# A change to a kernel

A Trainium2 kernel in raw Bass. Each change is traced through the code before it is run; then its result is given, and at the end why.

## The inputs

The reference program's inputs, by name, type and shape:

~~~text
x: float32 [6250, 512]
src: int32 [106250]
dst: int32 [106250]
L0_gnn_W: float32 [512, 512]
L0_gnn_b: float32 [512]
L0_gnn_gamma: float32 [512]
L0_gnn_beta: float32 [512]
L0_ffn_gate_w: float32 [16, 512]
L0_ffn_re_w1: float32 [16, 512, 256]
L0_ffn_re_b1: float32 [16, 256]
L0_ffn_re_w2: float32 [16, 256, 512]
L0_ffn_re_b2: float32 [16, 512]
L0_ffn_se_w1: float32 [2, 512, 256]
L0_ffn_se_b1: float32 [2, 256]
L0_ffn_se_w2: float32 [2, 256, 512]
L0_ffn_se_b2: float32 [2, 512]
~~~

## The kernel

This version passes the check below. Parts that the changes do not touch are left out, as marked.

~~~python
from contextlib import ExitStack
import concourse.bass as bass
from concourse import mybir
F32 = mybir.dt.float32
F16 = mybir.dt.float16
I32 = mybir.dt.int32
ALU = mybir.AluOpType
ACT = mybir.ActivationFunctionType
AX = mybir.AxisListType
P = 128
N = 6250
D = 512
KD = D // P
T = -(-N // P)
NP = T * P
# ... lines 16 to 18 left out
RING = 16
PACK = 2
LAG_PACKS = 3
LAG = (LAG_PACKS + 1) * PACK
CPART, CBLK = 128, 7
# ... lines 24 to 28 left out
YS = 1024.0
EPS = 1e-5
HID = 256
KH = HID // P
EXPERTS = 16
SHARED = 2
NE = EXPERTS + SHARED
TOP = 4
# ... lines 37 to 54 stand in the diff
        def ps(name, shape, dt):
            return ctx.enter_context(nc.psum_tensor(name, shape, dt))
        def sem(name):
            return ctx.enter_context(nc.semaphore(name))
        big = sb("big", [P, T * D], F32)
        x_all = big[:, :].rearrange("p (t d) -> p t d", d=D)
# ... lines 61 to 70 left out
        arena = sb("arena", [P, RING * 2 * D], F16)
# ... lines 72 to 93 left out
        ident = sb("ident", [P, P], F32)
        upper16 = sb("upper16", [P, P], F16)
        ones16 = sb("ones16", [P, P], F16)
        ident16 = sb("ident16", [P, P], F16)
# ... lines 98 to 115 left out
        sel_flat = sel[:, :, :].rearrange("p k n -> p (k n)")
# ... lines 117 to 127 left out
        wex_f = sb("wex_f", [P, 8], F32)
        wex_s = sb("wex_s", [P, 8], I32)
        scl = wex_s[:, :].bitcast(F32)
        scale_w1, scale_w2, scale_h, unscale_1, unscale_2 = (scl[:, i:i + 1] for i in range(5))
        b1c = sb("b1c", [P, NE * KH], F32)
# ... lines 133 to 135 left out
        gate = sb("gate", [P, KD, EXPERTS], F32)
# ... lines 137 to 140 left out
        ve2 = sb("ve2", [P, 2], F32)
        r2 = sb("r2", [P, 2], F32)
# ... lines 143 to 151 stand in the diff
            for shape, dt in specs:
                size = 1
                for q in shape:
                    size *= q
                width = size if dt == F16 else 2 * size
                v = base[:, at:at + width]
                if dt != F16:
                    v = v.bitcast(dt)
                if len(shape) > 1:
                    names = "abcd"[:len(shape)]
                    v = v.rearrange("p (" + " ".join(names) + ") -> p " + " ".join(names), **dict(zip(names, shape)))
                out_views.append(v)
# ... lines 164 to 188 stand in the diff
        s_wused = sem("s_wused")
        s_wlo = sem("s_wlo")
# ... lines 191 to 205 left out
        s_x1 = sem("s_x1")
# ... lines 207 to 209 left out
        s_xn = sem("s_xn")
# ... lines 211 to 219 left out
        s_bc = sem("s_bc")
# ... lines 221 to 229 left out
        s_tok = sem("s_tok")
        s_b2 = sem("s_b2")
# ... lines 232 to 238 stand in the diff
        s_l1 = sem("s_l1")
        s_g = sem("s_g")
        s_hlo = sem("s_hlo")
        s_l2 = sem("s_l2")
        s_y = sem("s_y")
        s_bst0 = sem("s_bst0")
        s_bst1 = sem("s_bst1")
        s_btab = sem("s_btab")
# ... lines 247 to 254 left out
        s_wraw, s_wst, s_xr, s_x1st, s_xnst = [s_wraw0, s_wraw1], [s_wst0, s_wst1], [s_xr0, s_xr1], [s_x1st0, s_x1st1], [s_xnst0, s_xnst1]
        s_wl, s_bst, s_yk, s_fl, s_ost = [s_wl0, s_wl1], [s_bst0, s_bst1], [s_yk0, s_yk1], [s_fl0, s_fl1], [s_ost0, s_ost1]
# ... lines 257 to 261 left out
        s_fd = sem("s_fd")
# ... lines 263 to 301 left out
        s_go = sem("s_go")
        block = ctx.enter_context(nc.Block())
        @block.sync
        def _(sp):
# ... lines 306 to 322 left out
            sp.sem_inc(s_ytab, 1)
            sp.dma_start(b1c[:, :], b1_cols).then_inc(s_b1, 16)
            sp.dma_start(gate[:, :, :], gate_t.rearrange("(k p) e -> p k e", p=P)).then_inc(s_gate, 16)
            def load_raw(e, j):
                sp.dma_start(wraw[:, j, 0, :].rearrange("p (k n) -> p k n", k=KD), w1[bass.ds(e, 1)].rearrange("e (k p) n -> p (e k) n", p=P)).then_inc(s_wraw[j], 16)
                sp.dma_start(wraw[:, j, 1, :].rearrange("p (k n) -> p k n", k=KH), w2[bass.ds(e, 1)].rearrange("e (k p) n -> p (e k) n", p=P)).then_inc(s_wraw[j], 16)
# ... lines 329 to 334 left out
            for j in range(2):
                sp.wait_ge(s_wused, NE + j - 1)
                load_raw(j, j)
            with sp.Fori(0, NE // 2 - 1) as i:
# ... lines 339 to 342 left out
            for j in range(2):
                sp.wait_ge(s_wlo, NE - 1 + j)
# ... lines 345 to 355 stand in the diff
                for j in range(2):
                    sp.wait_ge(s_u, 2 * h + j - 1)
                    sp.dma_start(xr[:, j, :], xt(x, 2 * h + j)).then_inc(s_xr[j], 16)
                    store_rows(2 * h + j - 2, j)
            sp.wait_ge(s_u, T - 2)
            sp.dma_start(xr[:, 0, :], xt(x, T - 1)).then_inc(s_xr[0], 16)
            for t in range(T - 3, T):
                store_rows(t, t % 2)
            for j in range(2):
                sp.wait_ge(s_x1st[j], 16 * ((T + 1 - j) // 2))
                sp.wait_ge(s_xnst[j], 16 * ((T + 1 - j) // 2))
# ... lines 367 to 398 stand in the diff
        def _(pool):
            n = [0]
            def link(ins):
                n[0] += 1
                ins.then_inc(s_pool, 1)
                pool.wait_ge(s_pool, n[0])
            pool.iota(iota_rep[:, :, :], [[1, P], [0, OH]], base=0, channel_multiplier=0,
                      allow_small_or_imprecise_dtypes=True).then_inc(s_const, 1)
            pool.iota(iota16[:, :], [[1, P]], base=0, channel_multiplier=0,
                      allow_small_or_imprecise_dtypes=True).then_inc(s_const, 1)
            pool.iota(iota_t[:, :], [[1, T]], base=0, channel_multiplier=0,
                      allow_small_or_imprecise_dtypes=True).then_inc(s_const, 1)
            pool.iota(tbase[:, :], [[P, T]], base=0, channel_multiplier=0,
                      allow_small_or_imprecise_dtypes=True).then_inc(s_const, 1)
            pool.iota(chunk_id[:, :], [[CPART, CBLK]], base=0, channel_multiplier=1,
                      allow_small_or_imprecise_dtypes=True).then_inc(s_const, 1)
# ... lines 415 to 419 left out
            pool.affine_select(out=ident[:, :], in_=ones[:, :], pattern=[[-1, P]], compare_op=ALU.is_equal,
                               fill=0.0, base=0, channel_multiplier=1).then_inc(s_const, 1)
# ... lines 422 to 434 left out
            pool.sem_inc(s_landed, CPAD)
            def gathers(g, first):
                for q in range(RING // PACK):
                    pool.wait_ge(s_sel, CPAD + g * RING + (q + 1) * PACK)
                    pool.sem_inc(s_go, 1)
                    for k in range(q * PACK, (q + 1) * PACK):
                        pool.indirect_dma_start(rows[:, k, :], None, ytab, bass.IndirectOffsetOnAxis(ap=idx[:, k:k + 1], axis=0)).then_inc(s_gather[q], 16)
                    if q >= LAG_PACKS or not first:
                        pool.wait_ge(s_gather[(q - LAG_PACKS) % (RING // PACK)], (g + 1 if q >= LAG_PACKS else g) * 16 * PACK)
                        pool.sem_inc(s_landed, PACK)
            gathers(0, True)
            with pool.Fori(1, groups) as g:
                gathers(g, False)
            for q in range(RING // PACK - LAG_PACKS, RING // PACK):
                pool.wait_ge(s_gather[q], groups * 16 * PACK)
# ... lines 450 to 503 stand in the diff
                    pool.sem_inc(s_go, 1)
                pool.tensor_copy(idx4[:, j, :], slot_i[:, bass.ds(t, 1), :].rearrange("p a k -> p (a k)")).then_inc(s_i4, 1)
                pool.wait_ge(s_i4, t + 1)
                pool.sem_inc(s_go, 1)
                for k in range(TOP):
                    pool.indirect_dma_start(yk[:, j, k, :], None, btab, bass.IndirectOffsetOnAxis(ap=idx4[:, j, k:k + 1], axis=0)).then_inc(s_yk[j], 16)
# ... lines 510 to 516 left out
        def _(dve):
            n = [0]
            def link(ins):
                n[0] += 1
                ins.then_inc(s_cdve, 1)
                dve.wait_ge(s_cdve, n[0])
# ... lines 523 to 682 left out
            link(nc.vector.tensor_tensor(bn_b[:, :], hmv[:, :, 0], bn_a[:, :], ALU.mult))
            link(nc.vector.tensor_tensor(bn_b[:, :], bcol[:, 2, :], bn_b[:, :], ALU.subtract))
            link(nc.vector.tensor_scalar(c1[:, :], rstd[:, :], 1.0, None, ALU.add))
            link(nc.vector.scalar_tensor_tensor(c2[:, :], mv[:, :, 0], -1.0, rstd[:, :], ALU.mult, ALU.mult))
            dve.sem_inc(s_bn, 1)
            dve.sem_inc(s_hmv, 1)
            def residual(t, j, steady):
# ... lines 690 to 696 stand in the diff
                nc.vector.tensor_tensor(x1[:, j, :], bank[j][:, :], x1[:, j, :], ALU.add).then_inc(s_x1, 1)
                dve.wait_ge(s_x1, t + 1)
                nc.vector.bn_stats(st2[:, j, :], x1[:, j, :]).then_inc(s_st2, 1)
                dve.wait_ge(s_st2, t + 1)
                dve.sem_inc(s_go, 1)
                nc.vector.bn_aggr(mv2[:, j, :], st2[:, j, :]).then_inc(s_mv2, 1)
                dve.wait_ge(s_mv2, t + 1)
                nc.vector.tensor_scalar(ve2[:, j:j + 1], mv2[:, j, 1:2], EPS, None, ALU.add).then_inc(s_ve2, 1)
# ... lines 705 to 729 stand in the diff
            full = [P, T, EXPERTS]
            over = lambda a: a.unsqueeze(2).to_broadcast(full)
            dve.wait_ge(s_lgc, T)
            dve.wait_ge(s_bc, 5)
            link(V.tensor_reduce(vec_a[:, 0, :], logits, AX.X, ALU.max))
            V.tensor_tensor(probs, logits, over(vec_a[:, 0, :]), ALU.subtract).then_inc(s_sub, 1)
# ... lines 736 to 749 left out
            V.tensor_tensor(vec_a, top_v, top_v[:, 0:1, :].to_broadcast([P, TOP, T]), ALU.subtract).then_inc(s_topv, 1)
            dve.wait_ge(s_rank, 1)
            HG = T * EXPERTS // 2
# ... lines 753 to 769 left out
            while step < EXPERTS:
                link(V.tensor_copy(b_e[:, 0:step], a_e[:, 0:step]))
                link(V.tensor_tensor(b_e[:, step:], a_e[:, step:], a_e[:, 0:EXPERTS - step], ALU.add))
# ... lines 773 to 783 stand in the diff
            for k in range(TOP):
                link(V.tensor_tensor(tmp_a, hot[:, k], rank_s, ALU.mult))
                link(V.tensor_reduce(r_f[:, :, k], tmp_a, AX.X, ALU.add))
            link(V.tensor_copy(slot_i, r_f))
            ti = tmp_b.rearrange("p t e -> p (t e)")[:, 0:T * TOP].bitcast(I32).rearrange("p (t k) -> p t k", k=TOP)
# ... lines 789 to 798 left out
            def places(t, wait):
                for k in range(TOP):
                    j = k % 2
                    if wait or k >= 2:
                        dve.wait_ge(s_inv, t * TOP + k - 1)
                    nc.vector.tensor_scalar(oh_r[:, j, :], iota16[:, :], r_f[:, bass.ds(t, 1), k:k + 1].rearrange("p a k -> p (a k)"), None, ALU.is_equal)
                    bcol_tk = b_f[:, bass.ds(t, 1), k:k + 1].rearrange("p a k -> p (a k)")
                    nc.vector.tensor_scalar(oh_b[:, j, 0, :], iota_b, bcol_tk, pcol[:, 0:1], ALU.is_equal, ALU.mult)
                    nc.vector.tensor_scalar(oh_b[:, j, 1, :], iota_b, bcol_tk, iota_t[:, bass.ds(t, 1)], ALU.is_equal, ALU.mult).then_inc(s_ohr, 1)
            places(0, False)
# ... lines 809 to 828 stand in the diff
                    if m == 0 and wait:
                        dve.wait_ge(s_l2, b)
                    nc.vector.tensor_scalar(hh[:, m, :], g_s[:, m, :], scale_h, None, ALU.mult).then_inc(s_hhi, 1)
# ... lines 832 to 872 stand in the diff
            def rows_hi(g, k):
                t = g * GRP + k
                nc.scalar.activation(z[:, k, :], x_all[:, bass.ds(t, 1), :].rearrange("p a d -> p (a d)"), ACT.Identity, bias=ybi[:, bass.ds(t, 1)],
                                     scale=ysc[:, bass.ds(t, 1)]).then_inc(s_z, 1)
                act.wait_ge(s_z, t + 1)
                nc.scalar.activation(yrow[:, k, 0:D], z[:, k, :], ACT.Copy).then_inc(s_yhi, 1)
# ... lines 879 to 889 left out
            def finish_tile(t, par, more=True):
# ... lines 891 to 893 left out
                nc.scalar.activation(agg_s[:, :], agg_b[par][:, :], ACT.Copy, scale=dinv_ys[:, bass.ds(t, 1)]).then_inc(s_aggs, 1)
                act.wait_ge(s_at, t + 2)
                nc.scalar.activation(agg_ts[:, :, :], at_ps[:, :, :], ACT.Copy).then_inc(s_ats, 1)
# ... lines 897 to 907 left out
            def gelu_tile(t, j, steady):
                if steady:
                    act.wait_ge(s_t1, t - 1)
                for m in range(KD):
                    last = nc.scalar.activation(g_tile[:, j, m, :], h_t[:, m, bass.ds(t * P, P)], ACT.Gelu, bias=bn_b[:, m:m + 1], scale=bn_a[:, m:m + 1])
                last.then_inc(s_gelu, 1)
            def norm_row(t, j, steady):
# ... lines 915 to 922 stand in the diff
                    act.wait_ge(s_lg, t - 1)
                nc.scalar.activation(x_ts[:, j], cut(2 + j, KD), ACT.Copy).then_inc(s_xT, 1)
# ... lines 925 to 944 left out
            act.wait_ge(s_sub, 1)
# ... lines 946 to 972 stand in the diff
            nc.tensor.matmul(deg_ps[:, 0:T], ones[0:1, 0:P], ones[0:1, 0:T], start=True, stop=False)
            with pe.Fori(0, NB // 2) as i:
                for k in range(2):
                    pe.wait_ge(s_oh, 4 * i + 2 * k + 2)
                    for c in range(OH):
                        mm = nc.tensor.matmul(deg_ps[:, 0:T], oh_l[:, k, :, c], oh_h[:, k, :, c], start=False, stop=False)
                    mm.then_inc(s_ohused, 1)
            nc.tensor.matmul(deg_ps[:, 0:T], zero16[:, 0:P], zero16[:, 0:T], start=False, stop=True).then_inc(s_deg, 1)
            pe.wait_ge(s_rng, 1)
            for a in range(2):
                mm = nc.tensor.transpose(rt_ps[0:T, a * CPART:(a + 1) * CPART], rng[:, a, :], ident[0:CPART, 0:CPART])
            mm.then_inc(s_rt, 1)
# ... lines 985 to 992 left out
            pe.sem_inc(s_agg, 1)
            pe.sem_inc(s_consumed, RING + CPAD)
# ... lines 995 to 1012 left out
            def turn(t):
                pe.wait_ge(s_aggs, t + 3)
                for k in range(KD):
                    mm = nc.tensor.transpose(at_ps[:, k, :], agg_s[:, k * P:(k + 1) * P], ident[:, :])
                mm.then_inc(s_at, 1)
# ... lines 1018 to 1056 left out
            def gate_logits(t, j, steady):
# ... lines 1058 to 1060 left out
                for m in range(KD):
                    mm = nc.tensor.matmul(bank[4 + j][:, 0:EXPERTS], x_ts[:, j, m, :], gate[:, m, :], start=(m == 0), stop=(m == KD - 1))
# ... lines 1063 to 1085 left out
            HG = T * EXPERTS // 2
            for h in range(2):
                nc.tensor.matmul(bank[h][:, 0:HG], upper16[:, :], mflat[:, h * HG:(h + 1) * HG], start=True, stop=True)
                mm = nc.tensor.matmul(bank[2 + h][:, 0:HG], ones16[:, :], mflat[:, h * HG:(h + 1) * HG], start=True, stop=True)
            mm.then_inc(s_rank, 1)
            nc.tensor.matmul(bank[4][:, 0:2 * RB], zero16[:, 0:P], zero16[:, 0:2 * RB], start=True, stop=False)
            with pe.Fori(0, T) as t:
                for k in range(TOP):
# ... lines 1094 to 1118 stand in the diff
                    for q in range(2):
# ... lines 1120 to 1137 stand in the diff
    from concourse.bass_utils import run_bass_kernel_spmd
    nc = bacc.Bacc("TRN2", target_bir_lowering=False, num_devices=1)
    edges = CPAD * P - EDGES
    dst_rows = np.pad(np.asarray(dst), (0, edges), constant_values=NP).reshape(CPAD, P)
    src_rows = np.pad(np.asarray(src), (0, edges)).reshape(CPAD, P)
    laid = {
        "x": np.pad(np.asarray(x), ((0, NP - N), (0, 0))),
# ... lines 1145 to 1164 left out
~~~

## The check

Each version is built for the chip and then run in the instruction-level simulator with its race detector on. The run must end, and the outputs must be finite and agree with the reference within bounds. A version can fail by a data race, a semaphore race, a deadlock, NaN or inf, wrong values, a read of memory that it has not written, or a refusal by the build. The simulator fills memory that was never written with NaN and refuses most reads of bytes that still belong to an earlier tile.

## Change 1, to the kernel above

~~~diff
--- before.py
+++ after.py
@@ -37,18 +37,18 @@
 SB = 2 * P
 ROUTED_SB = (NP * TOP + EXPERTS * SB) // SB
 SHARED_SB = -(-NP // SB)
-NSB = ROUTED_SB + SHARED * SHARED_SB
 RB = 2 * ROUTED_SB
+UNITS = SHARED * KH
 WL = KD * HID
 MAX_FROM, SPLIT_FROM = 2, 29
-assert NSB % 2 == 0 and KH * D == WL and 2 * (SPLIT_FROM - (MAX_FROM + NE + 1)) > LAG and SPLIT_FROM + NE <= T
+assert ROUTED_SB % 2 == 0 and SHARED == 2 and EXPERTS % 2 == 0 and T == 2 * SHARED_SB - 1 and SHARED_SB % 2 == 1 and KH * D == WL and 2 * (SPLIT_FROM - (MAX_FROM + NE + 1)) > LAG and SPLIT_FROM + NE <= T
 assert CPAD >= CHUNKS + RING - 1 and NB % 2 == 0 and T == GRP * GRP
 def gnn_ffn(nc, x, src_cols, dst_cols, dst_rows, w_t, b_cols, gamma_cols, beta_cols, gate_t, w1, b1_cols, w2, b2, out):
     ytab = nc.dram_tensor("ytab", [NP, 2 * D], F16, kind="Internal").ap()
     x1tab = nc.dram_tensor("x1tab", [NP, D], F32, kind="Internal").ap()
-    xntab = nc.dram_tensor("xntab", [NP, D], F32, kind="Internal").ap()
+    xntab = nc.dram_tensor("xntab", [NP, 2 * D], F16, kind="Internal").ap()
     wtab = nc.dram_tensor("wtab", [NE, P, 4 * WL], F16, kind="Internal").ap()
-    btab = nc.dram_tensor("btab", [NSB * SB, D], F32, kind="Internal").ap()
+    btab = nc.dram_tensor("btab", [ROUTED_SB * SB, D], F32, kind="Internal").ap()
     with ExitStack() as ctx:
         def sb(name, shape, dt):
             return ctx.enter_context(nc.sbuf_tensor(name, shape, dt))
@@ -143,9 +143,9 @@
         nb2 = sb("nb2", [P, 2], F32)
         idx4 = sb("idx4", [P, 2, TOP], I32)
         idx2 = sb("idx2", [P, 2, 2], I32)
-        start_f = sb("start_f", [1, NE + 1], F32)
-        start_i = sb("start_i", [1, NE + 1], I32)
-        eb_i = sb("eb_i", [1, NSB], I32)
+        start_f = sb("start_f", [1, EXPERTS + 1], F32)
+        start_i = sb("start_i", [1, EXPERTS + 1], I32)
+        eb_i = sb("eb_i", [1, ROUTED_SB], I32)
         big16 = big[:, :].bitcast(F16)
         def views(base, specs):
             at, out_views = 0, []
@@ -164,25 +164,30 @@
                 at += width
             return out_views
         logits, wk, slot_i, tok_i = views(wraw[:, :, :, :].rearrange("p a b n -> p (a b n)").bitcast(F16), [
-            ((T, EXPERTS), F32), ((T, TOP), F32), ((T, TOP), I32), ((2 * NSB + 2,), I32)])
+            ((T, EXPERTS), F32), ((T, TOP), F32), ((T, TOP), I32), ((2 * ROUTED_SB + 2,), I32)])
         xr, x1, xn, x_ts, g_tile = views(arena, [((2, D), F32)] * 3 + [((2, KD, P), F32)] * 2)
+        xn_row, b2s = views(arena[:, 12288:], [((2, 2 * D), F16), ((SHARED, D), F32)])
+        x1b = sel_flat.bitcast(F32).rearrange("p (a d) -> p a d", a=2)
         G = (T, EXPERTS)
         (probs, hot, tmp_a, tmp_b, cum_a, cum_b, rank_s, mask16, rev16, top_v, vec_a, vec_b, r_f, b_f, tval,
          oh_r, oh_b, iota_b, pcol, ebt, iota_sb) = views(big16, [
             (G, F32), ((TOP,) + G, F32), (G, F32), (G, F32), (G, F32), (G, F32), (G, F32), (G, F16), (G, F32), ((TOP, T), F32),
             ((TOP, T), F32), ((TOP, T), F32), ((T, TOP), F32), ((T, TOP), F32), ((T,), F32),
-            ((2, P), F16), ((2, 2, RB), F16), ((RB,), F16), ((2,), F32), ((NSB, NE), F32), ((NSB,), F32)])
+            ((2, P), F16), ((2, 2, RB), F16), ((RB,), F16), ((2,), F32), ((ROUTED_SB, EXPERTS), F32), ((ROUTED_SB,), F32)])
         (tot_e, pre_e, pre_e2, blk_e) = views(arena[:, 10240:], [((EXPERTS,), F32), ((EXPERTS,), F32), ((EXPERTS,), F32), ((EXPERTS,), I32)])
-        tok_f = views(arena[:, 11264:], [((2 * NSB + 2,), F32)])[0]
-        wsb, b2r, xg, xh, xl, g_s, hh, hl, y_s = views(big16, [
-            ((2, 4 * WL), F16), ((NE, D), F32), ((2, D), F32), ((2, KD, P), F16), ((2, KD, P), F16),
-            ((KH, SB), F32), ((KH, SB), F16), ((KH, SB), F16), ((2, 2, D), F32)])
-        yk, x1r, sh_r, acc = views(big16, [((2, TOP, D), F32), ((2, D), F32), ((2, SHARED, D), F32), ((2, D), F32)])
+        tok_f = views(arena[:, 11264:], [((2 * ROUTED_SB + 2,), F32)])[0]
+        wsb, b2r, xg, x_hl, g_s, hh, hl, y_s, xs = views(big16, [
+            ((2, 4 * WL), F16), ((EXPERTS, D), F32), ((2, 2 * D), F16), ((2, 2, KD, P), F16),
+            ((KH, SB), F32), ((KH, SB), F16), ((KH, SB), F16), ((2, 2, D), F32), ((2, 2, 2 * D), F16)])
+        yk, x1r, acc, gs_s, hhs, hls = views(arena, [
+            ((2, TOP, D), F32), ((2, D), F32), ((2, D), F32), ((UNITS, SB), F32), ((UNITS, SB), F16), ((UNITS, SB), F16)])
+        half_unscale = wex_f[:, 5:6]
         bank = [ps(f"bank{i}", [P, 512], F32) for i in range(8)]
         deg_ps, rt_ps = bank[0], bank[1]
         agg_b = [bank[2], bank[3]]
         def cut(b, k, w=P):
             return bank[b][:, 0:k * w].rearrange("p (k n) -> p k n", k=k)
+        turned = [bank[q][:, :].bitcast(F16).rearrange("p (u k n) -> p u k n", u=2, k=KD) for q in range(2)]
         at_ps, ht_ps, wm_ps = cut(4, KD), cut(5, KD), cut(6, 3)
         s_wraw0 = sem("s_wraw0")
         s_wraw1 = sem("s_wraw1")
@@ -232,7 +237,21 @@
         s_wl0 = sem("s_wl0")
         s_wl1 = sem("s_wl1")
         s_ig = sem("s_ig")
-        s_xg = sem("s_xg")
+        s_xg = [sem(f"s_xg{q}") for q in range(2)]
+        s_b2s = sem("s_b2s")
+        s_x1b = sem("s_x1b")
+        s_xnh = sem("s_xnh")
+        s_xnl = sem("s_xnl")
+        s_xs = [sem(f"s_xs{w}") for w in range(2)]
+        s_st = sem("s_st")
+        s_sxh = sem("s_sxh")
+        s_sxl = sem("s_sxl")
+        s_sl1 = sem("s_sl1")
+        s_sg = sem("s_sg")
+        s_shh = sem("s_shh")
+        s_shl = sem("s_shl")
+        s_sl2 = sem("s_sl2")
+        s_base = sem("s_base")
         s_t = sem("s_t")
         s_xhi = sem("s_xhi")
         s_xlo = sem("s_xlo")
@@ -345,11 +364,12 @@
                 sp.dma_start(wtab[NE - 2 + j], wspl[:, j, :]).then_inc(s_wst[j], 16)
             sp.wait_ge(s_hmv, 1)
             xt = lambda tab, t: tab[bass.ds(t * P, P), :]
+            sp.dma_start(b2s, b2[EXPERTS:NE].unsqueeze(0).to_broadcast([P, SHARED, D])).then_inc(s_b2s, 16)
             def store_rows(t, j):
-                sp.wait_ge(s_x1, t + 1)
-                sp.dma_start(xt(x1tab, t), x1[:, j, :]).then_inc(s_x1st[j], 16)
-                sp.wait_ge(s_xn, t + 1)
-                sp.dma_start(xt(xntab, t), xn[:, j, :]).then_inc(s_xnst[j], 16)
+                sp.wait_ge(s_x1b, t + 1)
+                sp.dma_start(xt(x1tab, t), x1b[:, j, :]).then_inc(s_x1st[j], 16)
+                sp.wait_ge(s_xnl, t + 1)
+                sp.dma_start(xt(xntab, t), xn_row[:, j, :]).then_inc(s_xnst[j], 16)
             for t in range(2):
                 sp.dma_start(xr[:, t, :], xt(x, t)).then_inc(s_xr[t], 16)
             with sp.Fori(1, T // 2) as h:
@@ -367,32 +387,39 @@
                 sp.wait_ge(s_wst[j], 16 * (NE // 2))
             sp.sem_inc(s_atab, 1)
             sp.wait_ge(s_tok, 1)
-            sp.dma_start(b2r[:, :, :], b2.unsqueeze(0).to_broadcast([P, NE, D])).then_inc(s_b2, 16)
+            sp.dma_start(b2r[:, :, :], b2[0:EXPERTS].unsqueeze(0).to_broadcast([P, EXPERTS, D])).then_inc(s_b2, 16)
             for j in range(2):
                 sp.dma_start(wsb[:, j, :], wtab[j]).then_inc(s_wl[j], 16)
+            def load_xs(s, w, nq):
+                sp.dma_start(xs[:, w, 0:nq, :], xntab[bass.ds(s * SB, nq * P), :].rearrange("(q p) d -> p q d", q=nq)).then_inc(s_xs[w], 16)
+            def load_x1(t, q):
+                sp.dma_start(x1r[:, q, :], xt(x1tab, t)).then_inc(s_fl[q], 16)
+            for w in range(2):
+                load_xs(w, w, 2)
+                load_x1(w, w)
             with sp.Fori(1, NE // 2) as i:
                 for j in range(2):
-                    done = sp.value_load(start_i[0:1, bass.ds(2 * i + j - 1, 1)], min_val=1, max_val=NSB)
+                    done = sp.value_load(start_i[0:1, bass.ds(2 * i + j - 1, 1)], min_val=1, max_val=ROUTED_SB)
                     sp.wait_ge(s_l2, done)
                     sp.dma_start(wsb[:, j, :], wtab[bass.ds(2 * i + j, 1)].rearrange("e p n -> p (e n)")).then_inc(s_wl[j], 16)
-            sp.wait_ge(s_btab, 1)
-            def load_f(t, j):
-                sp.dma_start(x1r[:, j, :], xt(x1tab, t)).then_inc(s_fl[j], 16)
-                for q in range(SHARED):
-                    sp.dma_start(sh_r[:, j, q, :], btab[bass.ds((ROUTED_SB + q * SHARED_SB) * SB + t * P, P), :]).then_inc(s_fl[j], 16)
-            def store_f(t, j):
+            def store_out(t, q):
                 sp.wait_ge(s_acc, t + 1)
-                sp.dma_start(xt(out, t), acc[:, j, :]).then_inc(s_ost[j], 16)
-            for t in range(2):
-                load_f(t, t)
-            with sp.Fori(1, T // 2) as h:
-                for j in range(2):
-                    store_f(2 * h + j - 2, j)
-                    load_f(2 * h + j, j)
-            store_f(T - 3, 0)
-            load_f(T - 1, 0)
-            store_f(T - 2, 1)
-            store_f(T - 1, 0)
+                sp.dma_start(xt(out, t), acc[:, q, :]).then_inc(s_ost[q], 16)
+            def refill(s, w, xs_nq, x1_nq):
+                if xs_nq:
+                    sp.wait_ge(s_st, 2 * s)
+                    load_xs(s + 1, w, xs_nq)
+                for q in range(x1_nq):
+                    sp.wait_ge(s_base, 2 * s + q + 1)
+                    load_x1(2 * s + q, q)
+                for q in range(2):
+                    store_out(2 * s - 2 + q, q)
+            with sp.Fori(1, SHARED_SB // 2) as h:
+                for j in range(2):
+                    refill(2 * h + j - 1, j, 2, 2)
+            refill(SHARED_SB - 2, 0, 1, 2)
+            refill(SHARED_SB - 1, 1, 0, 1)
+            store_out(T - 1, 0)
             for j in range(2):
                 sp.wait_ge(s_ost[j], 16 * ((T + 1 - j) // 2))
         @block.gpsimd
@@ -450,54 +477,61 @@
                 pool.sem_inc(s_landed, PACK)
             pool.wait_ge(s_bnv, 1)
             pool.tensor_tensor(bn_a[:, :], bn_v[:, :], mhalf[:, 0:KD], ALU.pow).then_inc(s_bnr, 1)
-            def rstd2(t, j):
+            def rstd2(t, j, steady):
                 pool.wait_ge(s_ve2, t + 1)
                 pool.sem_inc(s_go, 1)
                 pool.tensor_tensor(r2[:, j:j + 1], ve2[:, j:j + 1], mhalf[:, 0:1], ALU.pow).then_inc(s_r2, 1)
+                if steady:
+                    pool.wait_ge(s_x1st[j], 8 * (t - j))
+                    pool.sem_inc(s_go, 1)
+                pool.tensor_tensor(x1b[:, j, :], x1[:, j, :], b2s[:, 0, :], ALU.add).then_inc(s_x1b, 1)
+            pool.wait_ge(s_b2s, 16)
+            link(pool.tensor_tensor(b2s[:, 0, :], b2s[:, 0, :], b2s[:, 1, :], ALU.add))
+            link(pool.tensor_scalar(b2s[:, 0, :], b2s[:, 0, :], 1.0 / SHARED, None, ALU.mult))
             for t in range(2):
-                rstd2(t, t)
+                rstd2(t, t, False)
             with pool.Fori(1, T // 2) as h:
                 for j in range(2):
                     pool.wait_ge(s_nb2, 2 * h + j - 1)
                     pool.sem_inc(s_go, 1)
                     pool.wait_ge(s_xn, 2 * h + j - 1)
                     pool.sem_inc(s_go, 1)
-                    rstd2(2 * h + j, j)
+                    rstd2(2 * h + j, j, True)
             pool.wait_ge(s_xn, T - 2)
-            rstd2(T - 1, 0)
+            rstd2(T - 1, 0, True)
             pool.wait_ge(s_lgc, T)
             pool.iota(rev16, [[0, T], [-1, EXPERTS]], base=EXPERTS, channel_multiplier=0, allow_small_or_imprecise_dtypes=True).then_inc(s_bc, 1)
             pool.iota(iota_b, [[1, RB]], base=0, channel_multiplier=0, allow_small_or_imprecise_dtypes=True).then_inc(s_bc, 1)
             pool.iota(pcol, [[0, 2]], base=0, channel_multiplier=1, allow_small_or_imprecise_dtypes=True).then_inc(s_bc, 1)
-            pool.iota(iota_sb, [[1, NSB]], base=0, channel_multiplier=0, allow_small_or_imprecise_dtypes=True).then_inc(s_bc, 1)
-            pool.iota(tok_f, [[P, 2 * NSB + 2]], base=-RB * P, channel_multiplier=1, allow_small_or_imprecise_dtypes=True).then_inc(s_bc, 1)
+            pool.iota(iota_sb, [[1, ROUTED_SB]], base=0, channel_multiplier=0, allow_small_or_imprecise_dtypes=True).then_inc(s_bc, 1)
+            pool.iota(tok_f, [[P, RB + 2]], base=-RB * P, channel_multiplier=1, allow_small_or_imprecise_dtypes=True).then_inc(s_bc, 1)
             pool.wait_ge(s_tok, 1)
             pool.wait_ge(s_atab, 1)
             def gather(b, j, wait):
                 pool.tensor_copy(idx2[:, j, :], tok_i[:, bass.ds(2 * b, 2)]).then_inc(s_ig, 1)
                 pool.wait_ge(s_ig, b + 1)
                 pool.sem_inc(s_go, 1)
-                if wait:
-                    pool.wait_ge(s_t, b)
-                    pool.sem_inc(s_go, 1)
                 for q in range(2):
-                    pool.indirect_dma_start(xg[:, q, :], None, xntab, bass.IndirectOffsetOnAxis(ap=idx2[:, j, q:q + 1], axis=0)).then_inc(s_xg, 16)
+                    if wait:
+                        pool.wait_ge(s_t, 2 * b + q - 1)
+                        pool.sem_inc(s_go, 1)
+                    pool.indirect_dma_start(xg[:, q, :], None, xntab, bass.IndirectOffsetOnAxis(ap=idx2[:, j, q:q + 1], axis=0)).then_inc(s_xg[q], 16)
             def store_y(b, j):
                 pool.wait_ge(s_y, 2 * b + 4)
                 pool.sem_inc(s_go, 1)
                 pool.dma_start(btab[bass.ds(b * SB, SB), :].rearrange("(q p) d -> p q d", q=2), y_s[:, j, :, :]).then_inc(s_bst[j], 16)
             gather(0, 0, False)
             gather(1, 1, True)
-            with pool.Fori(1, NSB // 2) as h:
+            with pool.Fori(1, ROUTED_SB // 2) as h:
                 for j in range(2):
                     gather(2 * h + j, j, True)
                     store_y(2 * h + j - 2, j)
-            gather(NSB, 0, True)
-            store_y(NSB - 2, 0)
-            store_y(NSB - 1, 1)
+            gather(ROUTED_SB, 0, True)
+            store_y(ROUTED_SB - 2, 0)
+            store_y(ROUTED_SB - 1, 1)
             for j in range(2):
-                pool.wait_ge(s_bst[j], 16 * (NSB // 2))
-            pool.sem_inc(s_btab, 1)
+                pool.wait_ge(s_bst[j], 16 * (ROUTED_SB // 2))
+            pool.sem_inc(s_go, 1)
             def gather4(t, j, wait):
                 if wait:
                     pool.wait_ge(s_acc, t - 1)
@@ -690,7 +724,7 @@
                 dve.wait_ge(s_xr[j], 8 * (t - j) + 16)
                 if steady:
                     dve.wait_ge(s_xn, t - 1)
-                    dve.wait_ge(s_x1st[j], 8 * (t - j))
+                    dve.wait_ge(s_x1b, t - 1)
                 nc.vector.tensor_scalar(x1[:, j, :], xr[:, j, :], c1[:, bass.ds(t, 1)], c2[:, bass.ds(t, 1)], ALU.mult, ALU.add).then_inc(s_u, 1)
                 dve.wait_ge(s_u, t + 1)
                 dve.wait_ge(s_t1, t + 1)
@@ -705,25 +739,34 @@
             def shift(t, j):
                 dve.wait_ge(s_r2, t + 1)
                 nc.vector.scalar_tensor_tensor(nb2[:, j:j + 1], mv2[:, j, 0:1], -1.0, r2[:, j:j + 1], ALU.mult, ALU.mult).then_inc(s_nb2, 1)
+            def low_row(t, j):
+                dve.wait_ge(s_xnh, t + 1)
+                nc.vector.scalar_tensor_tensor(xn_row[:, j, D:2 * D], xn[:, j, :], YS, xn_row[:, j, 0:D], ALU.mult, ALU.subtract).then_inc(s_xnl, 1)
             def keep_logits(t, j):
                 dve.wait_ge(s_lg, t + 1)
                 nc.vector.tensor_copy(logits[:, bass.ds(t, 1), :], bank[4 + j][:, 0:EXPERTS].unsqueeze(1)).then_inc(s_lgc, 1)
             residual(0, 0, False)
             shift(0, 0)
             residual(1, 1, False)
+            low_row(0, 0)
             shift(1, 1)
             residual(2, 0, True)
+            low_row(1, 1)
             shift(2, 0)
             residual(3, 1, True)
+            keep_logits(0, 0)
+            low_row(2, 0)
             shift(3, 1)
-            keep_logits(0, 0)
             with dve.Fori(2, T // 2) as h:
                 for j in range(2):
                     residual(2 * h + j, j, True)
                     keep_logits(2 * h + j - 3, 1 - j)
+                    low_row(2 * h + j - 1, 1 - j)
                     shift(2 * h + j, j)
             residual(T - 1, 0, True)
+            low_row(T - 2, 1)
             shift(T - 1, 0)
+            low_row(T - 1, 0)
             for t in range(T - 4, T):
                 keep_logits(t, t % 2)
             V = nc.vector
@@ -773,11 +816,10 @@
                 a_e, b_e, step = b_e, a_e, 2 * step
             link(V.tensor_tensor(b_e, a_e, tot_e, ALU.subtract))
             link(V.tensor_copy(start_f[:, 0:EXPERTS], b_e[0:1, :]))
-            for q in range(SHARED + 1):
-                link(V.memset(start_f[:, EXPERTS + q:EXPERTS + q + 1], float(ROUTED_SB + q * SHARED_SB)))
+            link(V.memset(start_f[:, EXPERTS:EXPERTS + 1], float(ROUTED_SB)))
             link(V.tensor_copy(start_i[:, :], start_f[:, :]))
-            link(V.tensor_tensor(ebt[0:1], iota_sb[0:1, :].unsqueeze(2).to_broadcast([1, NSB, NE]),
-                                 start_f[:, 0:NE].unsqueeze(1).to_broadcast([1, NSB, NE]), ALU.is_ge))
+            link(V.tensor_tensor(ebt[0:1], iota_sb[0:1, :].unsqueeze(2).to_broadcast([1, ROUTED_SB, EXPERTS]),
+                                 start_f[:, 0:EXPERTS].unsqueeze(1).to_broadcast([1, ROUTED_SB, EXPERTS]), ALU.is_ge))
             link(V.tensor_reduce(iota_sb[0:1, :], ebt[0:1], AX.X, ALU.add))
             link(V.tensor_scalar(eb_i[:, :], iota_sb[0:1, :], 1.0, None, ALU.subtract))
             link(V.scalar_tensor_tensor(rank_s, b_e.unsqueeze(1).to_broadcast(full), float(SB), rank_s, ALU.mult, ALU.add))
@@ -809,20 +851,17 @@
             with dve.Fori(1, T) as t:
                 places(t, True)
             dve.wait_ge(s_inv, T * TOP + 1)
-            for q in range(SHARED):
-                a0 = 2 * (ROUTED_SB + q * SHARED_SB)
-                if q:
-                    link(V.tensor_scalar(tok_f[:, a0:a0 + 2 * SHARED_SB + 2], tok_f[:, a0:a0 + 2 * SHARED_SB + 2], -2.0 * SHARED_SB * P, None, ALU.add))
             link(V.tensor_scalar(tok_f, tok_f, 0.0, float(NP - 1), ALU.max, ALU.min))
             link(V.tensor_copy(tok_f[:, 0:RB], bank[4][:, 0:RB]))
             link(V.scalar_tensor_tensor(tok_f[:, 0:RB], bank[4][:, RB:2 * RB], float(P), tok_f[:, 0:RB], ALU.mult, ALU.add))
             link(V.tensor_copy(tok_i, tok_f))
             dve.sem_inc(s_tok, 1)
             def low_x(b):
-                dve.wait_ge(s_xhi, 2 * b + 2)
                 for q in range(2):
-                    last = nc.vector.scalar_tensor_tensor(xl[:, q], cut(q, KD), YS, xh[:, q], ALU.mult, ALU.subtract)
-                last.then_inc(s_xlo, 1)
+                    dve.wait_ge(s_t, 2 * b + q + 1)
+                    if q == 0:
+                        dve.wait_ge(s_l1, KH * b + 1)
+                    nc.vector.tensor_copy(x_hl[:, q, 1], turned[q][:, 1]).then_inc(s_xlo, 1)
             def hidden(b, wait):
                 for m in range(KH):
                     dve.wait_ge(s_g, 2 * b + m + 3)
@@ -832,41 +871,68 @@
                     dve.wait_ge(s_hhi, 2 * b + m + 1)
                     nc.vector.scalar_tensor_tensor(hl[:, m, :], g_s[:, m, :], scale_h, hh[:, m, :], ALU.mult, ALU.subtract).then_inc(s_hlo, 1)
             def results(b, j, wait):
-                e = dve.value_load(eb_i[0:1, bass.ds(b, 1)], min_val=0, max_val=NE - 1)
+                e = dve.value_load(eb_i[0:1, bass.ds(b, 1)], min_val=0, max_val=EXPERTS - 1)
                 dve.wait_ge(s_l2, b + 1)
                 if wait:
                     dve.wait_ge(s_bst[j], 8 * (b - j))
                 for q in range(2):
                     nc.vector.scalar_tensor_tensor(y_s[:, j, q, :].unsqueeze(1), bank[4 + q][:, :].unsqueeze(1), unscale_2, b2r[:, bass.ds(e, 1), :], ALU.mult, ALU.add).then_inc(s_y, 1)
             dve.wait_ge(s_b2, 16)
+            dve.sem_inc(s_l1, 1)
+            link(V.tensor_scalar(half_unscale, unscale_2, 1.0 / SHARED, None, ALU.mult))
             low_x(0)
             for b in range(2):
                 hidden(b, b > 0)
                 low_x(b + 1)
                 results(b, b, False)
-            with dve.Fori(1, NSB // 2) as h:
+            with dve.Fori(1, ROUTED_SB // 2) as h:
                 for j in range(2):
                     hidden(2 * h + j, True)
                     low_x(2 * h + j + 1)
                     results(2 * h + j, j, True)
-            def combine(t, j, wait):
-                dve.wait_ge(s_fl[j], 24 * (t - j) + 48)
-                if wait:
-                    dve.wait_ge(s_ost[j], 8 * (t - j))
-                V.tensor_tensor(acc[:, j, :], sh_r[:, j, 0, :], sh_r[:, j, 1, :], ALU.add).then_inc(s_fd, 1)
-                dve.wait_ge(s_fd, 5 * t + 1)
-                V.scalar_tensor_tensor(acc[:, j, :], acc[:, j, :], 1.0 / SHARED, x1r[:, j, :], ALU.mult, ALU.add).then_inc(s_fd, 1)
-                dve.wait_ge(s_yk[j], 32 * (t - j) + 64)
+            def low_s(s, nq):
+                for q in range(nq):
+                    dve.wait_ge(s_st, 2 * s + q + 1)
+                    nc.vector.tensor_copy(x_hl[:, q, 1], turned[q][:, 1]).then_inc(s_sxl, 1)
+            def hidden_s(s, units, nq):
+                for u in units:
+                    dve.wait_ge(s_sg, UNITS * s + u + 3)
+                    nc.vector.tensor_scalar(hhs[:, u, 0:nq * P], gs_s[:, u, 0:nq * P], scale_h, None, ALU.mult).then_inc(s_shh, 1)
+                    dve.wait_ge(s_shh, UNITS * s + u + 1)
+                    nc.vector.scalar_tensor_tensor(hls[:, u, 0:nq * P], gs_s[:, u, 0:nq * P], scale_h, hhs[:, u, 0:nq * P], ALU.mult, ALU.subtract).then_inc(s_shl, 1)
+            def base(s, nq, wait):
+                dve.wait_ge(s_sl2, s + 1)
+                for q in range(nq):
+                    dve.wait_ge(s_fl[q], 16 * s + 16)
+                    if wait:
+                        dve.wait_ge(s_ost[q], 16 * s)
+                    V.scalar_tensor_tensor(acc[:, q, :], bank[4 + q][:, :], half_unscale, x1r[:, q, :], ALU.mult, ALU.add).then_inc(s_base, 1)
+            def choices(s, q):
+                t = 2 * s + q
+                dve.wait_ge(s_yk[q], 64 * s + 64)
+                dve.wait_ge(s_base, t + 3)
                 for k in range(TOP):
-                    dve.wait_ge(s_fd, 5 * t + k + 2)
-                    V.scalar_tensor_tensor(acc[:, j, :], yk[:, j, k, :], wk[:, bass.ds(t, 1), k:k + 1].rearrange("p a k -> p (a k)"), acc[:, j, :],
+                    if k:
+                        dve.wait_ge(s_fd, (TOP - 1) * t + k)
+                    V.scalar_tensor_tensor(acc[:, q, :], yk[:, q, k, :], wk[:, bass.ds(t, 1), k:k + 1].rearrange("p a k -> p (a k)"), acc[:, q, :],
                                            ALU.mult, ALU.add).then_inc(s_fd if k < TOP - 1 else s_acc, 1)
-            for t in range(2):
-                combine(t, t, False)
-            with dve.Fori(1, T // 2) as h:
-                for j in range(2):
-                    combine(2 * h + j, j, True)
-            combine(T - 1, 0, True)
+            def step_s(s, nq, next_nq, wait):
+                base(s - 1, 2, wait)
+                choices(s - 1, 0)
+                hidden_s(s, range(0, KH), nq)
+                choices(s - 1, 1)
+                hidden_s(s, range(KH, UNITS), nq)
+                low_s(s + 1, next_nq)
+            low_s(0, 2)
+            hidden_s(0, range(UNITS), 2)
+            low_s(1, 2)
+            step_s(1, 2, 2, False)
+            with dve.Fori(2, SHARED_SB - 2) as s:
+                step_s(s, 2, 2, True)
+            step_s(SHARED_SB - 2, 2, 1, True)
+            step_s(SHARED_SB - 1, 1, 0, True)
+            base(SHARED_SB - 1, 1, True)
+            choices(SHARED_SB - 1, 0)
         @block.scalar
         def _(act):
             act.wait_ge(s_ysc, 1)
@@ -915,8 +981,12 @@
                 act.wait_ge(s_nb2, t + 1)
                 if steady:
                     act.wait_ge(s_t2, t - 1)
+                    act.wait_ge(s_xnl, t - 1)
+                nc.scalar.activation(xn[:, j, :], x1[:, j, :], ACT.Identity, bias=nb2[:, j:j + 1], scale=r2[:, j:j + 1]).then_inc(s_xn, 1)
+                if steady:
                     act.wait_ge(s_xnst[j], 8 * (t - j))
-                nc.scalar.activation(xn[:, j, :], x1[:, j, :], ACT.Identity, bias=nb2[:, j:j + 1], scale=r2[:, j:j + 1]).then_inc(s_xn, 1)
+                act.wait_ge(s_xn, t + 1)
+                nc.scalar.activation(xn_row[:, j, 0:D], xn[:, j, :], ACT.Copy, scale=YS).then_inc(s_xnh, 1)
             def keep_turned(t, j, steady):
                 act.wait_ge(s_t2, t + 1)
                 if steady:
@@ -946,27 +1016,44 @@
             nc.scalar.activation(probs, probs, ACT.Exp).then_inc(s_exp, 1)
             act.wait_ge(s_topv, 1)
             nc.scalar.activation(vec_a, vec_a, ACT.Exp).then_inc(s_exp2, 1)
-            def high_x(b, wait):
-                act.wait_ge(s_t, b + 1)
-                if wait:
-                    act.wait_ge(s_l1, 2 * b)
+            def high_x(b):
                 for q in range(2):
-                    nc.scalar.activation(xh[:, q], cut(q, KD), ACT.Copy, scale=YS).then_inc(s_xhi, 1)
+                    act.wait_ge(s_t, 2 * b + q + 1)
+                    if q == 0:
+                        act.wait_ge(s_l1, KH * b + 1)
+                    nc.scalar.activation(x_hl[:, q, 0], turned[q][:, 0], ACT.Copy).then_inc(s_xhi, 1)
             def gelu(b, wait):
-                e = act.value_load(eb_i[0:1, bass.ds(b, 1)], min_val=0, max_val=NE - 1)
+                e = act.value_load(eb_i[0:1, bass.ds(b, 1)], min_val=0, max_val=EXPERTS - 1)
                 for m in range(KH):
-                    act.wait_ge(s_l1, 2 * b + m + 1)
+                    act.wait_ge(s_l1, 2 * b + m + 2)
                     if wait:
                         act.wait_ge(s_hlo, 2 * b + m - 1)
                     nc.scalar.activation(g_s[:, m, :], bank[2 + m][:, 0:SB], ACT.Gelu, bias=b1c[:, bass.ds(e * KH + m, 1)], scale=unscale_1).then_inc(s_g, 1)
             act.sem_inc(s_g, 2)
             act.wait_ge(s_tok, 1)
-            high_x(0, False)
+            high_x(0)
             gelu(0, False)
-            high_x(1, True)
-            with act.Fori(1, NSB) as b:
+            high_x(1)
+            with act.Fori(1, ROUTED_SB) as b:
                 gelu(b, True)
-                high_x(b + 1, True)
+                high_x(b + 1)
+            def high_s(s, nq):
+                for q in range(nq):
+                    act.wait_ge(s_st, 2 * s + q + 1)
+                    nc.scalar.activation(x_hl[:, q, 0], turned[q][:, 0], ACT.Copy).then_inc(s_sxh, 1)
+            def gelu_s(s, nq):
+                for u in range(UNITS):
+                    act.wait_ge(s_sl1, UNITS * s + u + 1)
+                    nc.scalar.activation(gs_s[:, u, 0:nq * P], bank[2 + u % 2][:, 0:nq * P], ACT.Gelu,
+                                         bias=b1c[:, EXPERTS * KH + u:EXPERTS * KH + u + 1], scale=unscale_1).then_inc(s_sg, 1)
+            act.sem_inc(s_sg, 2)
+            high_s(0, 2)
+            with act.Fori(0, SHARED_SB - 2) as s:
+                gelu_s(s, 2)
+                high_s(s + 1, 2)
+            gelu_s(SHARED_SB - 2, 2)
+            high_s(SHARED_SB - 1, 1)
+            gelu_s(SHARED_SB - 1, 1)
         @block.tensor
         def _(pe):
             pe.wait_ge(s_const, 13)
@@ -1094,25 +1181,31 @@
                     pe.wait_ge(s_ohr, t * TOP + k + 1)
                     nc.tensor.matmul(bank[4][:, 0:2 * RB], oh_r[:, k % 2, :], oh_b[:, k % 2].rearrange("p a b -> p (a b)"), start=False, stop=False).then_inc(s_inv, 1)
             nc.tensor.matmul(bank[4][:, 0:2 * RB], zero16[:, 0:P], zero16[:, 0:2 * RB], start=False, stop=True).then_inc(s_inv, 1)
-            def turn_rows(b):
-                pe.wait_ge(s_xg, 32 * b + 32)
-                for q in range(2):
+            def turn(dst, src):
+                for u in range(2):
                     for m in range(KD):
-                        mm = nc.tensor.transpose(bank[q][:, m * P:(m + 1) * P], xg[:, q, m * P:(m + 1) * P], ident[:, :])
-                mm.then_inc(s_t, 1)
+                        mm = nc.tensor.transpose(dst[:, u, m, :], src[:, u * D + m * P:u * D + (m + 1) * P], ident16[:, :])
+                return mm
+            def turn_rows(b, q):
+                pe.wait_ge(s_xg[q], 16 * b + 16)
+                turn(turned[q], xg[:, q, :]).then_inc(s_t, 1)
+            def halves(w):
+                return (wsb[:, w, 0:2 * WL].rearrange("p (s k n) -> p s k n", s=2, k=KD),
+                        wsb[:, w, 2 * WL:4 * WL].rearrange("p (s k n) -> p s k n", s=2, k=KH))
+            def first_layer(o, w1_parts, m, nq):
+                for k in range(KD):
+                    for u, v in ((0, 0), (0, 1), (1, 0)):
+                        mm = nc.tensor.matmul(o, w1_parts[:, u, k, m * P:(m + 1) * P], x_hl[:, 0:nq, v, k, :], start=(k == 0 and u == 0 and v == 0),
+                                              stop=(k == KD - 1 and u == 1))
+                return mm
             def superblock(b, w):
-                W1 = wsb[:, w, 0:2 * WL].rearrange("p (s k n) -> p s k n", s=2, k=KD)
-                W2 = wsb[:, w, 2 * WL:4 * WL].rearrange("p (s k n) -> p s k n", s=2, k=KH)
-                pe.wait_ge(s_xlo, b + 1)
+                W1, W2 = halves(w)
+                pe.wait_ge(s_xhi, 2 * b + 2)
+                pe.wait_ge(s_xlo, 2 * b + 2)
                 for m in range(KH):
                     pe.wait_ge(s_g, 2 * b + m + 1)
-                    o = bank[2 + m][:, 0:SB].rearrange("p (q n) -> p q n", q=2)
-                    for k in range(KD):
-                        for u, v in ((0, xh), (0, xl), (1, xh)):
-                            mm = nc.tensor.matmul(o, W1[:, u, k, m * P:(m + 1) * P], v[:, :, k, :], start=(k == 0 and u == 0 and v is xh),
-                                                  stop=(k == KD - 1 and u == 1))
-                    mm.then_inc(s_l1, 1)
-                turn_rows(b + 1)
+                    first_layer(bank[2 + m][:, 0:SB].rearrange("p (q n) -> p q n", q=2), W1, m, 2).then_inc(s_l1, 1)
+                turn_rows(b + 1, 0)
                 pe.wait_ge(s_y, 2 * b + 2)
                 for m in range(KH):
                     pe.wait_ge(s_hlo, 2 * b + m + 1)
@@ -1120,18 +1213,59 @@
                         for u, v in ((0, hh), (0, hl), (1, hh)):
                             mm = nc.tensor.matmul(bank[4 + q][:, :], v[:, m, q * P:(q + 1) * P], W2[:, u, m, :], start=(m == 0 and u == 0 and v is hh),
                                                   stop=(m == KH - 1 and u == 1))
+                    if m == 0:
+                        turn_rows(b + 1, 1)
                 mm.then_inc(s_l2, 1)
             pe.wait_ge(s_tok, 1)
             pe.sem_inc(s_y, 2)
-            turn_rows(0)
-            with pe.Fori(0, NE // 2) as i:
+            for q in range(2):
+                turn_rows(0, q)
+            with pe.Fori(0, EXPERTS // 2) as i:
                 for w in range(2):
                     pe.wait_ge(s_wl[w], 16 * i + 16)
                     pe.sem_inc(s_go, 1)
-                    b_from = pe.value_load(start_i[0:1, bass.ds(2 * i + w, 1)], min_val=0, max_val=NSB)
-                    b_to = pe.value_load(start_i[0:1, bass.ds(2 * i + w + 1, 1)], min_val=1, max_val=NSB)
+                    b_from = pe.value_load(start_i[0:1, bass.ds(2 * i + w, 1)], min_val=0, max_val=ROUTED_SB)
+                    b_to = pe.value_load(start_i[0:1, bass.ds(2 * i + w + 1, 1)], min_val=1, max_val=ROUTED_SB)
                     with pe.Fori(b_from, b_to) as b:
                         superblock(b, w)
+            def turn_s(s, w, q):
+                pe.wait_ge(s_xs[w], 8 * (s - w) + 16)
+                turn(turned[q], xs[:, w, q, :]).then_inc(s_st, 1)
+            def shared_block(s, w, nq, next_nq):
+                pe.wait_ge(s_sxh, 2 * s + nq)
+                pe.wait_ge(s_sxl, 2 * s + nq)
+                for u in range(UNITS):
+                    pe.wait_ge(s_sg, UNITS * s + u + 1)
+                    o = bank[2 + u % 2][:, 0:nq * P].rearrange("p (q n) -> p q n", q=nq)
+                    first_layer(o, halves(u // KH)[0], u % KH, nq).then_inc(s_sl1, 1)
+                if next_nq:
+                    turn_s(s + 1, 1 - w, 0)
+                pe.wait_ge(s_base, 2 * s + 2)
+                for u in range(UNITS):
+                    W2 = halves(u // KH)[1]
+                    pe.wait_ge(s_shl, UNITS * s + u + 1)
+                    for q in range(nq):
+                        for part, v in ((0, hhs), (0, hls), (1, hhs)):
+                            mm = nc.tensor.matmul(bank[4 + q][:, :], v[:, u, q * P:(q + 1) * P], W2[:, part, u % KH, :], start=(u == 0 and part == 0 and v is hhs),
+                                                  stop=(u == UNITS - 1 and part == 1))
+                    if u == 1 and next_nq == 2:
+                        turn_s(s + 1, 1 - w, 1)
+                mm.then_inc(s_sl2, 1)
+            pe.wait_ge(s_xhi, 2 * ROUTED_SB + 2)
+            pe.wait_ge(s_xlo, 2 * ROUTED_SB + 2)
+            pe.wait_ge(s_g, KH * ROUTED_SB + 2)
+            pe.wait_ge(s_y, 2 * ROUTED_SB + 2)
+            for w in range(2):
+                pe.wait_ge(s_wl[w], 16 * (NE // 2))
+            pe.sem_inc(s_base, 2)
+            for q in range(2):
+                turn_s(0, 0, q)
+            with pe.Fori(0, SHARED_SB // 2 - 1) as h:
+                for w in range(2):
+                    shared_block(2 * h + w, w, 2, 2)
+            shared_block(SHARED_SB - 3, 0, 2, 2)
+            shared_block(SHARED_SB - 2, 1, 2, 1)
+            shared_block(SHARED_SB - 1, 0, 1, 0)
 def kernel(x, src, dst, L0_gnn_W, L0_gnn_b, L0_gnn_gamma, L0_gnn_beta, L0_ffn_gate_w, L0_ffn_re_w1, L0_ffn_re_b1, L0_ffn_re_w2, L0_ffn_re_b2, L0_ffn_se_w1, L0_ffn_se_b1, L0_ffn_se_w2, L0_ffn_se_b2):
     import numpy as np
     import concourse.bacc as bacc
~~~

### Trace

1. The hunks, in order.
 - Constants: NSB goes, UNITS=4 comes. `xntab` becomes [NP, 2D] F16 and `btab` shrinks to ROUTED_SB*SB rows.
 - `start_f`, `start_i`, `eb_i` shrink.
 - Views: `xn_row` and `b2s` at arena 12288, `x1b` over `sel`, `x_hl` and `xs` in `big16`, `yk`, `x1r`, `acc`, `gs_s`, `hhs`, `hls` in the arena, and `turned` as F16 views of banks 0 and 1.
 - Semaphores `s_xg[q]`, `s_xs[w]`, `s_st`, `s_base` and others are new.
 - SP: stores `x1b` and `xn_row`, loads `xs` and `x1r`, and has a new `refill` loop.
 - Pool: bias mean, `x1b`, per-q gathers.
 - DVE: `low_row`, new `low_x`, shared blocks, `base`, `choices`.
 - ACT: `xn_row` high half, `high_x`, `gelu_s`, `high_s`.
 - PE: F16 `turn`, `first_layer`, `shared_block`.

2. Sizes. T=49, ROUTED_SB=(25088+4096)/256=114, SHARED_SB=25, so the assertions on 114, 25 and 49=2*25-1 hold. The arena has 16384 F16 columns. `xn_row` takes 12288..14336 and `b2s` 14336..16384. The later views take 8192+2048+2048+2048+1024+1024=16384, an exact fit. `big16` has 50176 columns. The FFN views end at 8192+16384+2048+2048+1024+512+512+4096+4096=38912, and the routing views end at 25366. No view runs over.

3. Do the new arena views meet live data? `b2s` covers gather rows 14 and 15. SP loads it after `s_hmv`. Pool waits for its last gathers before it writes `bn_a`, and DVE reads `bn_a` before `dve.sem_inc(s_hmv, 1)`, so those gathers have landed. `x1b` reuses `sel`, whose declaration is left out; its PE reads precede the statistics. `x1r` replaces `g_tile` only after `s_tok`. `gs_s` replaces `xn_row`: SP waited for both `s_xnst` totals before loading `xs`, and that load leads PE and then ACT. These overlays are ordered.

4. Residual phase, t=2. DVE overwrites `x1[0]` after `s_xn>=1` and `s_x1b>=1`, which covers ACT's and Pool's reads. Pool rewrites `x1b[0]` after `s_x1st[0]>=16`. ACT rewrites `xn[0]` after `s_xnl>=1` and `xn_row[0]` after `s_xnst[0]>=16`. `low_row(t)` waits `s_xnh>=t+1`. SP's store waits `s_xnl>=t+1`, so both halves exist.

5. Can that phase deadlock? `low_row(t-1)` stands before `shift(t)` and needs `norm_row(t-1)`. That needs `nb2(t-1)`, already issued, and the store of t-3, which needs `low_row(t-3)`. Neither needs `shift(t)`. The final `low_row(T - 1, 0)` gives `s_xnl`=49, matching `store_rows(48)`. ACT's and PE's loop order here is left out; the printed edges show no cycle.

6. Routed gathers. `gather(1)` waits `s_t>=1` for q=0 and `s_t>=2` for q=1, the turns of block 0. `gather(114)` waits 227 and 228, and `tok_i` has columns 228 and 229. `s_xg[q]` never has two DMAs in flight, since each new one follows the turn that waited for the old one.

7. Routed counts. `s_l1` starts at 1 by DVE. `high_x(b)` waits 2b+1, `gelu(b)` waits 2b+m+2, and the final value is 229, which `low_x(114)` needs. PE's first increment needs `s_xlo`, which follows DVE's increment, so the two sources cannot be confused. PE finally waits `s_xhi>=230`, `s_xlo>=230`, `s_g>=230`, `s_y>=230`; 115*2 and 2+228 supply them.

8. Weights. SP waits `start_i[2i+j-1]`; the last two indices are 15 and 16, inside 17 entries. Expert 16 lands in slot 0 and 17 in slot 1. PE waits 144 on both, nine loads each, and `halves(u // KH)` selects them rightly.

9. Shared blocks. In `refill(1,0,..)`, `s_st>=2` frees `xs[0]` and `s_base>=3` frees `x1r[0]`. A middle trip s=10 waits `s_st>=20` and `s_base>=21,22`. The last load waits `s_base>=49`, given by `base(23)`. `base(s)` waits `s_ost[q]>=16s`, supplied by `refill(s)`. `choices(24,0)` waits `s_base>=51`=2+49. `gs_s` is rewritten only after PE's second layer of the former block, which waited `s_shl`. `hhs` is rewritten after `s_sl2`. The final store totals are 25 and 24 per slot. This closes.

10. Operands and values. F16 transposes into F16 views write aligned pairs at unit step, which the Trainium skill's PSUM page allows. DVE and ACT may read F16 from PSUM. `x1b` carries the mean shared bias and `half_unscale` halves the sum of both experts, so the arithmetic agrees.

11. Who reads banks 0 and 1 together? The old `low_x` waited `s_xhi`, so ACT had finished both banks before DVE started. Now ACT does `act.wait_ge(s_t, 2 * b + q + 1)` and reads `turned[q][:, 0]`. DVE does `dve.wait_ge(s_t, 2 * b + q + 1)` and reads `turned[q][:, 1]`. Both halves lie in the same 2 KiB bank: F16 columns 0..511 and 512..1023, all 128 partitions.

12. Does another wait separate them? For b=0, both need `s_t>=1` and `s_l1>=1`. DVE's own `sem_inc(s_l1)` comes shortly before `low_x(0)`, with one linked operation between, and ACT's read of bank 0 can be running meanwhile. For b=1 both need `s_t>=3` and `s_l1>=3`; ACT gets there after `gelu(0)`, DVE after `hidden(0)`. DVE's `s_g` wait in `hidden` proves the gelu done, not `high_x(1)`. `low_x` has no `s_xhi` wait, and ACT has no `s_xlo` wait. PE needs both, but only afterwards.

13. Is read beside read harmless? The Trainium skill's PSUM page says no: ScalarE-read with VectorE-read on one bank and quadrant raises `PSUM_COLLISION`, even at disjoint columns, and returns wrong data. `high_s` and `low_s` repeat the shape under a common `s_st` wait.

14. Weighing. Space, counts, waits and overlays close as far as printed. What remains is the unordered ACT and DVE reading of banks 0 and 1, first met at block 0 or 1 and repeated in every block. The bytes do not overlap, so a detector looking only at written bytes would let it through; one applying the bank rule stops there. The forecast is a bank conflict, with real doubt left for a pass.

Verdict before the run: it fails with a data race (chance of passing: 42 in 100).

### Result

The version failed with a data race.

~~~text
PsumBankConflict: PSUM bank conflict (core 0): DVE READ(bank0) and the earlier Activation READ(bank0) both use PSUM bank 0, partitions 0-31, and nothing orders them: the earlier instruction is Activation instruction #787 and engine DVE is only synchronized with Activation instructions through #786.
Prior Instruction I-4102 : ACT Activation wait:S[s_l1]>=1 out=[dt.float16@big_set+26624:[[50176, 128], [1, 512]]] in=[dt.float16@bank0_set:[[1024, 128], [1, 512]], 0, 1, 0] func=ActivationFunctionType.Copy  update:S[s_xhi]++1
Current Instruction I-3098 : DVE TensorCopy wait:S[s_l1]>=1 out=[dt.float16@big_set+27136:[[50176, 128], [1, 512]]] in=[dt.float16@bank0_set+512:[[1024, 128], [1, 512]]]  update:S[s_xlo]++1
~~~

## Trying a fix

Steps 11 to 13 found it: Activation #787 is `high_x(0)` reading bank 0, the DVE TensorCopy at `bank0_set+512` is `low_x(0)`, both released by `s_l1`>=1. DVE must wait for ACT's read of each bank; `low_s` needs the same through `s_sxh`.

~~~diff
--- before.py
+++ after.py
@@ -859,5 +859,5 @@
             def low_x(b):
                 for q in range(2):
-                    dve.wait_ge(s_t, 2 * b + q + 1)
+                    dve.wait_ge(s_xhi, 2 * b + q + 1)
                     if q == 0:
                         dve.wait_ge(s_l1, KH * b + 1)
@@ -893,5 +893,5 @@
             def low_s(s, nq):
                 for q in range(nq):
-                    dve.wait_ge(s_st, 2 * s + q + 1)
+                    dve.wait_ge(s_sxh, 2 * s + q + 1)
                     nc.vector.tensor_copy(x_hl[:, q, 1], turned[q][:, 1]).then_inc(s_sxl, 1)
             def hidden_s(s, units, nq):
~~~

ACT raises `s_xhi` and `s_sxh` after its own turn wait, so DVE inherits that order. PE rewrites either bank only after both readers' counts. `low_x(114)` needs 230 and `low_s(24, 1)` needs 49, both supplied. ACT's `high_x(b + 1)` needs nothing that DVE issues after `low_x(b + 1)`, so no cycle appears. The risk is a later fault in the shared phase, which this run never reached. Chance of passing: 82 in 100.

The patched version passed the check.

The run confirms that waits on `s_xhi` and `s_sxh` are enough for the check, in the shared phase too; the `low_s` hunk was not tested alone, and the patched version was not run on a chip. The patch cures the fault: DVE now follows ACT on each bank. It gives up both engines reading one bank together; ACT may still read bank 1 beside DVE on bank 0. The check asks for no further change.

## Why change 1 failed

The Trainium skill's PSUM page decides it: two engines must not use one bank and quadrant together, two reads included. Before the change `low_x` held `dve.wait_ge(s_xhi, 2 * b + 2)`, which put DVE's reads after ACT's; the change removed it. A chip would be harmed whenever the reads overlap in time, by `PSUM_COLLISION` and, in most cases, wrong data. This kernel on a chip is not run.

The trace in hindsight. The forecast was right. Steps 11 to 13 decided it and hold. The result settles the doubt in step 14: the checker does apply the bank rule to two reads of different bytes, and the pair is met at block 0. The message's offset 26624 agrees with step 2's sizes for `wsb`, `b2r` and `xg`: 8192+16384+2048. Step 3 on `sel` and step 5 on the ACT and PE loop order rested on left-out lines. The same shape in `high_s` and `low_s` was named from the code alone, since the failing run stopped before it; the patched version orders those reads too and passes.

To carry over. When a change removes a wait between two different engines that use PSUM, check whether their accesses can meet in one 2 KiB bank and one quadrant of 32 partitions. If they can, something must still order them. Disjoint columns and read-only access do not make it safe.
